# A change to a kernel

A Trainium2 kernel in raw Bass. Each change is traced through the code before it is run; then its result is given, and at the end why.

## The inputs

From the reference program:

~~~python
kernel_name = 'mk_xattn_ffn_d1_seqx_r2_6e24f9'
~~~

The reference program's inputs, by name, type and shape:

~~~text
x: float32 [16, 512, 1024]
ctx_512: float32 [16, 512, 256]
L0_xattn_Wc: float32 [1024, 1024]
L0_xattn_bc: float32 [1024]
L0_ffn_gate_kernel: float32 [1024, 32]
L0_ffn_gate_proj: float32 [32, 1024, 384]
L0_ffn_up_proj: float32 [32, 1024, 384]
L0_ffn_down_proj: float32 [32, 384, 1024]
~~~

## The kernel

This version passes the check below. Parts that the changes do not touch are left out, as marked.

~~~python
import concourse.bass as bass
from concourse import mybir
from contextlib import ExitStack
F32 = mybir.dt.float32
F32R = mybir.dt.float32r
BF16 = mybir.dt.bfloat16
I32 = mybir.dt.int32
U32 = mybir.dt.uint32
ALU = mybir.AluOpType
ACT = mybir.ActivationFunctionType
AX = mybir.AxisListType
P = 128
EPS = 1e-5
TOP_K = 8
HEAD_DIM = 64
GROUP_HEADS = 4
# ... lines 17 to 21 left out
def wait(eng, sem, value):
    if isinstance(value, int) and value <= 0:
        return
    eng.wait_ge(sem, value)
class Chain:
    def __init__(self, eng, sem, before):
        self.eng, self.sem, self.before, self.n = eng, sem, before, 0
    def then(self, instruction):
        instruction.then_inc(self.sem, 1)
        self.n += 1
        self.eng.wait_ge(self.sem, self.before + self.n)
def moe_block(nc, x, ctx_in, Wc, bc, gate_w, gate_proj, up_proj, down_proj, out):
    B, S, D = x.shape
    CD = ctx_in.shape[2]
    E, _, M = gate_proj.shape
    T = B * S
    DC = D // P
    MC = M // P
    TC = ctx_in.shape[1] // P
    SC = S // P
    H = D // HEAD_DIM
    G = H // GROUP_HEADS
    HALF = 512
    NH = D // HALF
    TILES = T // P
# ... lines 47 to 53 left out
    SCHED_COLS = (MOST_TILES + 2 + P - 1) // P
# ... lines 55 to 64 left out
    with top:
        def sb(ctx, name, shape, dt):
            return ctx.enter_context(nc.sbuf_tensor(name, shape, dt))
        def sem(name):
            return top.enter_context(nc.semaphore(name))
        banks = [top.enter_context(nc.psum_tensor(f"bank{n}", [P, 512], F32)) for n in range(8)]
        ident = sb(top, "ident", [P, P], F32)
        slot_base = sb(top, "slot_base", [P, E], F32)
        expert_base = sb(top, "expert_base", [P, E], F32)
        attention_mem = ExitStack()
        with attention_mem:
# ... lines 76 to 78 left out
            before_bf = sb(attention_mem, "before_bf", [P, P], BF16)
            ones_bf = sb(attention_mem, "ones_bf", [P, P], BF16)
            gate_sb = sb(attention_mem, "gate_sb", [P, DC, E], F32)
# ... lines 82 to 84 left out
            setup_stage(nc, sb, sem, banks, Wc, bc, gate_w, xn_dram, table, out, ident, ident_r, before_bf,
                        ones_bf, gate_sb, bias_row, iota_e, token_id, slot_base, expert_base, WcT_hi, WcT_lo,
                        D=D, DC=DC, E=E, T=T, TABLE_ROWS=TABLE_ROWS)
            x_t = [sb(attention_mem, f"x_t{n}", [P, D], F32) for n in range(SC)]
            xn = sb(attention_mem, "xn", [P, D], F32)
            xq = sb(attention_mem, "xq", [P, H, 2, HEAD_DIM], F32R)
            qT = [sb(attention_mem, f"qT{n}", [P, H, P], F32R) for n in range(2)]
# ... lines 92 to 94 left out
            kT_swapped = sb(attention_mem, "kT_swapped", [P, G, 512], F32R)
# ... lines 96 to 104 left out
            x2 = sb(attention_mem, "x2", [P, D], F32)
            xn2 = sb(attention_mem, "xn2", [P, D], F32)
            xn2T = sb(attention_mem, "xn2T", [P, DC, P], F32)
# ... lines 108 to 121 left out
            logits = sb(attention_mem, "logits", [P, E], F32)
# ... lines 123 to 131 left out
            chosen = sb(attention_mem, "chosen", [P, E], BF16)
            pos = sb(attention_mem, "pos", [P, E], F32)
            slot_i = sb(attention_mem, "slot_i", [P, TOP_K], I32)
            entry = sb(attention_mem, "entry", [P, TOP_K, 2], I32)
            S_BANK, PT_BANK, O_BANK, MISC = banks[0:2], banks[2:4], banks[4:6], banks[6:8]
# ... lines 137 to 142 left out
            xn_ready, xq_hi_ready, xq_ready, xbias_ready = sem("xn_ready"), sem("xq_hi_ready"), sem("xq_ready"), sem("xbias_ready")
            qt_done, qt_copied = sem("qt_done"), sem("qt_copied")
            vhi_ready, vlo_ready, kt_done = sem("vhi_ready"), sem("vlo_ready"), sem("kt_done")
            kt_copied, kts_copied = sem("kt_copied"), sem("kts_copied")
            scores_done, max_ready, exp_ready = sem("scores_done"), sem("max_ready"), sem("exp_ready")
            inverse_turned = sem("inverse_turned")
            inverse_stored, inverse_wide, onorm_ready = sem("inverse_stored"), sem("inverse_wide"), sem("onorm_ready")
            inverse_ready = sem("inverse_ready")
# ... lines 151 to 156 stand in the diff
            xt2_done, xt2_copied, router_done, logits_copied = sem("xt2_done"), sem("xt2_copied"), sem("router_done"), sem("logits_copied")
            top_ready, topexp_ready, chosen_ready, rank_done = sem("top_ready"), sem("topexp_ready"), sem("chosen_ready"), sem("rank_done")
            rank_copied, entry_ready = sem("rank_copied"), sem("entry_ready")
            fence = {n: sem(f"fence_{n}") for n in ("dve", "pool", "sp")}
            BACK_STEPS = 12
            AHEAD = 3
# ... lines 163 to 182 stand in the diff
                    else:
                        self.next_b, self.next_s = b + 1, 0
            def all_tiles(eng, tile):
                for s in range(SC):
                    tile(Tile(0, s))
                with eng.Fori(1, B - 1) as b:
                    for s in range(SC):
# ... lines 190 to 202 stand in the diff
                def store(j):
                    sp.wait_ge(x2_ready, 2 * j + 2)
                    sp.dma_start(out[bass.ds(j * P, P), :], x2[:, :]).then_inc(x2_stored, 16)
                    sp.wait_ge(xn2_ready, j + 1)
                    sp.dma_start(xn_dram[bass.ds(j * P, P), :], xn2[:, :]).then_inc(xn2_stored, 16)
                def load_ctx(b):
                    wait(sp, vlo_ready, G * b)
                    sp.dma_start(ctx_sb[:, :, :], ctx_v[:, bass.ds(b, 1), :, :].rearrange("p b c d -> p (b c) d")
                                 ).then_inc(ctx_loaded, 16)
                def load_x(i, s):
                    wait(sp, x2_ready, 2 * (i - SC) + 2)
                    sp.dma_start(x_t[s][:, :], x_rows[bass.ds(i * P, P), :]).then_inc(x_in[s], 16)
                def hold(semaphore, value):
                    sp.wait_ge(semaphore, value)
                    sp.sem_inc(fence["sp"], 1)
# ... lines 218 to 249 left out
            def _(pool):
                def hold(semaphore, value):
                    if isinstance(value, int) and value <= 0:
                        return
                    pool.wait_ge(semaphore, value)
                    pool.sem_inc(fence["pool"], 1)
                def factors(f, mv, scale, chain, before, signal):
# ... lines 257 to 259 left out
                    def step(instruction):
                        nonlocal count
                        instruction.then_inc(chain, 1)
                        count += 1
                        hold(chain, count)
                    step(pool.tensor_scalar(column(VAR), mv[:, 1:2], EPS, None, ALU.add))
                    step(pool.tensor_scalar(column(ROOT).bitcast(I32), column(VAR).bitcast(I32), -0.5, ROOT_SEED, ALU.mult, ALU.add))
                    at, to, grown = ROOT, ROOT2, 1.0
                    for n in range(NEWTON_STEPS):
                        step(pool.tensor_scalar(column(ERR), column(at), column(at), column(VAR), ALU.mult, ALU.mult))
                        step(pool.tensor_scalar(column(to), column(ERR), -3.0 * grown * grown, column(at), ALU.add, ALU.mult))
                        at, to, grown = to, at, -2.0 * grown ** 3
                    pool.tensor_scalar(column(SCALE), column(at), scale / grown, None, ALU.mult).then_inc(signal, 1)
                    pool.tensor_scalar(column(SHIFT), mv[:, 0:1], column(at), -scale / grown, ALU.mult, ALU.mult).then_inc(signal, 1)
                def factors1(i):
# ... lines 275 to 284 stand in the diff
                    hold(xn2_ready, j)
                    factors(ln2, mv2, 1.0, pool2_chain, FACTOR_STEPS * j, ln2_ready)
                def normalise_out(i, g):
                    n = G * i + g
                    hold(osum_ready, 2 * n + 2)
                    hold(inverse_wide, 32 * n + 32)
                    hold(otlo_ready, n)
                    pool.tensor_tensor(o_norm[:, :, :], o_sum[:, :, :], inv_wide[g % 2][:, :, :], ALU.mult
                                       ).then_inc(onorm_ready, 1)
                def scatter(j, ks):
                    if ks[0] == 0:
                        hold(entry_ready, j + 1)
                    for k in ks:
                        pool.indirect_dma_start(
                            out=table, out_offset=bass.IndirectOffsetOnAxis(ap=slot_i[:, k:k + 1], axis=0),
                            in_=entry[:, k, :], in_offset=None, bounds_check=TABLE_ROWS - 1, oob_is_err=True,
# ... lines 301 to 325 stand in the diff
                def normalise1(i, s):
                    act.wait_ge(ln1_ready, 2 * i + 2)
                    wait(act, xq_ready, i)
                    act.activation(xn[:, :], x_t[s][:, :], ACT.Identity, bias=ln1[:, SHIFT:SHIFT + 1], scale=ln1[:, SCALE:SCALE + 1]
                                   ).then_inc(xn_ready, 1)
                def queries_hi(i):
                    act.wait_ge(xn_ready, i + 1)
                    wait(act, qt_done, 4 * i)
                    act.activation(xq[:, :, 0, :], xn[:, :].rearrange("p (h d) -> p h d", d=HEAD_DIM), ACT.Copy
# ... lines 335 to 341 stand in the diff
                    wait(act, pv_done, G * (SC * b - 1) + g + 1)
                    act.activation(v[:, :, g, 0, :], ctx_sb[:, :, g * HEAD_DIM:(g + 1) * HEAD_DIM], ACT.Copy
                                   ).then_inc(vhi_ready, 1)
                def copy_keys(b, g):
                    act.wait_ge(kt_done, G * b + g + 1)
                    act.activation(kT[:, g, :], O_BANK[g % 2][:, :], ACT.Copy).then_inc(kt_copied, 1)
                def exponent(i, h):
                    act.wait_ge(max_ready, H * i + h + 1)
                    wait(act, pt_done, H * i + h - 3)
# ... lines 351 to 354 left out
                def copy_probs_hi(i, h):
                    g, k = divmod(h, GROUP_HEADS)
                    act.wait_ge(pt_done, H * i + h + 1)
                    if k == 0:
                        wait(act, pv_done, G * i + g - 1)
                    act.activation(pT_hi[g % 2][:, :, k, :], PT_BANK[h % 2][:, :].rearrange("p (c t) -> p c t", c=TC),
                                   ACT.Copy).then_inc(pthi_copied, 1)
                def copy_out_low(i, g):
                    act.wait_ge(pv_done, G * i + g + 1)
                    wait(act, osum_ready, 2 * (G * i + g))
# ... lines 365 to 371 stand in the diff
                    act.wait_ge(ln2_ready, 2 * j + 2)
                    wait(act, xn2_stored, 16 * j)
                    wait(act, xt2_done, 2 * j)
                    act.activation(xn2[:, :], x2[:, :], ACT.Identity, bias=ln2[:, SHIFT:SHIFT + 1], scale=ln2[:, SCALE:SCALE + 1]
                                   ).then_inc(xn2_ready, 1)
                def copy_xn2(j, n):
# ... lines 378 to 384 stand in the diff
                    wait(act, entry_ready, j)
                    act.activation(top_e[:, :], top_v[:, :], ACT.Exp, bias=neg_top[:, :], accum_out=top_s[:, :]
                                   ).then_inc(topexp_ready, 1)
                def tile(t):
                    i = t.i
                    for h in range(H):
                        copy_probs_hi(i, h)
                        if h + AHEAD < H:
                            exponent(i, h + AHEAD)
                        elif t.next:
                            exponent(i + 1, h + AHEAD - H)
                        if h in OUT_SUM and (t.back1 or not OUT_SUM[h][0]):
# ... lines 397 to 419 stand in the diff
                queries_hi(0)
                copy_keys(0, 0)
                copy_keys(0, 1)
                for n in range(4):
                    copy_queries(0, 0, n)
# ... lines 425 to 438 stand in the diff
                    dve.bn_stats(bn[:, n, :], rows[:, n * HALF:(n + 1) * HALF]).then_inc(sum_chain, 1)
                    if n == 1:
# ... lines 441 to 443 left out
                def statistics1(i, s, n):
                    if n == 0:
                        dve.wait_ge(x_in[s], (i - s) * (16 // SC) + 16)
                        wait(dve, ln1_ready, 2 * i)
                    statistics(n, ln1_chain, 2 * i, bn1, mv1, x_t[s], stats1)
                def values_lo(b, g):
# ... lines 450 to 460 stand in the diff
                                      ).then_inc(max_ready, 1)
                def invert(i, g):
                    heads = slice(GROUP_HEADS * g, GROUP_HEADS * (g + 1))
                    dve.wait_ge(exp_ready, H * i + GROUP_HEADS * (g + 1))
                    dve.reciprocal(row_inv[:, heads], row_sum[:, heads]).then_inc(inverse_ready, 1)
                    dve.wait_ge(inverse_ready, G * i + g + 1)
                    wait(dve, inverse_stored, 64 * (G * i + g - 1))
# ... lines 468 to 473 left out
                def sum_out(i, g):
                    dve.wait_ge(olow_copied, G * i + g + 1)
                    wait(dve, onorm_ready, G * i + g)
                    for r in range(2):
                        hi, low = (o.rearrange("p (a two t) -> p a two t", two=2, t=P)[:, :, r, :]
                                   for o in (O_BANK[g % 2][0:HEAD_DIM, :], o_low[:, :]))
                        dve.tensor_tensor(o_sum[HEAD_DIM * r:HEAD_DIM * (r + 1), :, :], hi, low, ALU.add).then_inc(osum_ready, 1)
                def split_out_lo(i, g):
                    dve.wait_ge(othi_ready, G * i + g + 1)
                    dve.tensor_tensor(oT_lo[:, 2 * g:2 * g + 2, :], o_norm[:, :, :], oT_hi[:, 2 * g:2 * g + 2, :].bitcast(F32),
                                      ALU.subtract).then_inc(otlo_ready, 1)
                def residual(j, n, s):
                    cols = slice(n * HALF, (n + 1) * HALF)
                    dve.wait_ge(wo_done, NH * j + n + 1)
                    if n == 0:
# ... lines 489 to 495 stand in the diff
                    dve.wait_ge(x2_ready, 2 * j + n + 1)
# ... lines 497 to 503 stand in the diff
                    dve.sem_inc(fence["dve"], 1)
                    chain.then(dve.max(top_v[:, :], logits[:, :]))
                    dve.tensor_scalar(neg_top[:, :], top_v[:, 0:1], -1.0, None, ALU.mult).then_inc(top_ready, 1)
                    chain.then(dve.max_index(top_i[:, :], top_v[:, :], logits[:, :]))
                    chain.then(dve.tensor_copy(top_f[:, :], top_i[:, :]))
                    assert chain.n == 3
                def mark(j):
# ... lines 511 to 532 stand in the diff
                    chain.then(dve.tensor_scalar(token_id[:, :], token_id[:, :], float(P), None, ALU.add))
                    dve.wait_ge(topexp_ready, j + 1)
                    chain.then(dve.reciprocal(top_inv[:, :], top_s[:, :]))
                    chain.then(dve.tensor_scalar(entry[:, :, 1].bitcast(F32), top_e[:, :], top_inv[:, :], None, ALU.mult))
                    dve.sem_inc(entry_ready, 1)
                    assert chain.n == 4
# ... lines 539 to 574 stand in the diff
                            statistics2(i - 1, STATS2.index(h))
                dve.memset(row_inv[:, :], 0.0)
                for n in range(2):
# ... lines 578 to 611 stand in the diff
                    pe.wait_ge(vlo_ready, G * b + g + 1)
                    wait(pe, osum_ready, 2 * (G * (SC * b - 1) + g + 1))
                    for c in range(TC):
                        last = nc.tensor.transpose(O_BANK[g % 2][:, c * P:(c + 1) * P].bitcast(F32R),
                                                   v[:, c, g, :, :].rearrange("p two d -> p (two d)"), ident_r[:, :])
                    last.then_inc(kt_done, 1)
                def scores(b, s, i, h):
                    g = h // GROUP_HEADS
                    if h % 4 == 0:
                        pe.wait_ge(qt_copied, 4 * i + h // 4 + 1)
# ... lines 622 to 628 left out
                def transpose_probs(i, h):
                    pe.wait_ge(exp_ready, H * i + h + 1)
                    wait(pe, ptlo_copied, H * i + h - 1)
                    for c in range(TC):
                        last = nc.tensor.transpose(PT_BANK[h % 2][:, c * P:(c + 1) * P], probs[h % 4][:, c * P:(c + 1) * P],
                                                   ident[:, :])
                    last.then_inc(pt_done, 1)
                def values(b, s, i, g, cs):
                    if cs[0] == 0:
# ... lines 638 to 644 left out
                        if keys is not None:
                            pe.wait_ge(kt_copied, keys)
                            pe.wait_ge(kts_copied, 2 * keys)
                    for c in cs:
                        for p in (pT_hi, pT_lo):
                            last = nc.tensor.matmul(O_BANK[g % 2][:, :], v[:, c, g, :, :].rearrange("p two d -> p (two d)"),
                                                    p[g % 2][:, c, :, :].rearrange("p h t -> p (h t)"),
                                                    start=(c == 0 and p is pT_hi), stop=(c == TC - 1 and p is pT_lo))
# ... lines 653 to 688 stand in the diff
                    for h in range(H):
                        if h + AHEAD < H:
                            scores(t.b, t.s, i, h + AHEAD)
                        elif t.next:
                            scores(t.next_b, t.next_s, i + 1, h + AHEAD - H)
                        transpose_probs(i, h)
                        if h >= 4:
                            values(t.b, t.s, i, h // 4 - 1, (h % 4,))
# ... lines 697 to 716 stand in the diff
                    transpose_queries(0, n)
# ... lines 718 to 731 stand in the diff
                       SCHED_COLS=SCHED_COLS, TABLE_PAD=TABLE_PAD, LEAST_TILES=LEAST_TILES)
        experts_stage(nc, sb, sem, banks, sched_row, tiles_over, xn_dram, table, gate_proj, up_proj, down_v, out,
                      T=T, D=D, DC=DC, M=M, MC=MC, E=E, TABLE_PAD=TABLE_PAD, MOST_TILES=MOST_TILES, LEAST_TILES=LEAST_TILES)
def setup_stage(nc, sb, sem, banks, Wc, bc, gate_w, xn_dram, table, out, ident, ident_r, before_bf, ones_bf, gate_sb,
                bias_row, iota_e, token_id, slot_base, expert_base, WcT_hi, WcT_lo, *, D, DC, E, T, TABLE_ROWS):
# ... lines 737 to 739 left out
    with mem:
# ... lines 741 to 801 left out
        def _(pe):
            pe.wait_ge(ident_made, 1)
            pe.wait_ge(wc_loaded, 16)
            for k, (c, n) in enumerate(GROUPS):
                if k >= 2:
                    pe.wait_ge(wct_lo, k - 1)
                for m in range(4):
                    last = nc.tensor.transpose(banks[k % 2][:, m * P:(m + 1) * P], Wc_sb[:, 4 * n + m, c * P:(c + 1) * P],
                                               ident[:, :])
                last.then_inc(wct_done, 1)
def schedule_stage(nc, sb, sem, slot_base, expert_base, sched_dram, sched_row, tiles_over, *, T, E, SCHED_COLS, TABLE_PAD,
# ... lines 813 to 816 left out
    with mem:
# ... lines 818 to 835 left out
        mark = sb(mem, "mark", [P, 2, E], F32)
        mark0 = sb(mem, "mark0", [P, 2, E], F32)
        index = sb(mem, "index", [P, SCHED_COLS], F32)
# ... lines 839 to 939 left out
def experts_stage(nc, sb, sem, banks, sched_row, tiles_over, xn_dram, table, gate_proj, up_proj, down_v, out, *,
                  T, D, DC, M, MC, E, TABLE_PAD, MOST_TILES, LEAST_TILES):
    Q = SLOT_ROWS // P
    NH = D // 512
    OUT_GROUPS = Q * NH
    QUAD = 32
# ... lines 946 to 952 left out
    with mem:
# ... lines 954 to 973 left out
        D_BANK = (banks[6:8], banks[0:2], banks[2:4], banks[6:8])
# ... lines 975 to 999 left out
            def hold(semaphore, value):
                sp.wait_ge(semaphore, value)
                sp.sem_inc(fence["sp"], 1)
# ... lines 1003 to 1069 left out
            def hold(semaphore, value):
                if isinstance(value, int) and value <= 0:
                    return
                pool.wait_ge(semaphore, value)
                pool.sem_inc(fence["pool"], 1)
# ... lines 1075 to 1086 left out
            def scatter(t):
                hold(entry_kept, 16 * 2 * KQ * (t + 1))
                hold(scattered, 16 * Q * t)
                for q in range(Q):
                    hold(left_ready, Q * t + q + 1)
                    hold(right_ready, Q * t + q + 1)
                    pool.indirect_dma_start(
                        out=out, out_offset=bass.IndirectOffsetOnAxis(ap=entry_now[:, q, 0:1], axis=0),
                        in_=rows_out[:, q, :], in_offset=None, bounds_check=T + SLOT_ROWS - 1, oob_is_err=True,
                        compute_op=ALU.add).then_inc(scattered, 16)
# ... lines 1097 to 1326 left out
def kernel(**inputs):
# ... lines 1328 to 1333 left out
    for name in _INS:
        a = _np.ascontiguousarray(inputs[name])
        arrays[f"in_{name}"] = a
        args.append(nc.dram_tensor(f"in_{name}", a.shape, _mybir.dt.from_np(a.dtype), kind="ExternalInput").ap())
    B, S, D = inputs["x"].shape
# ... lines 1339 to 1342 left out
~~~

## The check

Each version is built for the chip and then run in the instruction-level simulator with its race detector on. The run must end, and the outputs must be finite and agree with the reference within bounds. A version can fail by a data race, a semaphore race, a deadlock, NaN or inf, wrong values, a read of memory that it has not written, or a refusal by the build. The simulator fills memory that was never written with NaN and refuses most reads of bytes that still belong to an earlier tile.

## Change 1, to the kernel above

~~~diff
--- before.py
+++ after.py
@@ -151,6 +151,7 @@
             pt_done, pthi_copied, ptlo_copied = sem("pt_done"), sem("pthi_copied"), sem("ptlo_copied")
             pv_done, olow_copied, osum_ready = sem("pv_done"), sem("olow_copied"), sem("osum_ready")
             othi_ready, otlo_ready = sem("othi_ready"), sem("otlo_ready")
+            out_read = sem("out_read")
             wo_done, x2_ready, back_chain, stats2 = sem("wo_done"), sem("x2_ready"), sem("back_chain"), sem("stats2")
             ln2_chain = sem("ln2_chain")
             pool2_chain, ln2_ready, xn2_ready = sem("pool2_chain"), sem("ln2_ready"), sem("xn2_ready")
@@ -163,20 +164,24 @@
             INVERT = {4 * g + 2: g for g in range(G)}
             OUT_SUM = {0: (1, 2), 4: (1, 3), 8: (0, 0), 12: (0, 1)}
             OUT_SPLIT = {h + 1: back_group for h, back_group in OUT_SUM.items()}
-            PROJECT = {1: ((0, 0, 2),), 2: ((0, 2, 4),), 3: ((0, 4, 6),), 4: ((1, 0, 2),), 5: ((1, 2, 5),),
-                       6: ((0, 6, 8),), 7: ((1, 5, 8),)}
-            NEXT_STATS, NEXT_NORM, NEXT_SPLIT, NEXT_QUERIES = (1, 2), 5, 6, (9, 10, 11, 12)
-            RESIDUAL, STATS2, NORM2, TRANSPOSE2, ROUTER = (7, 8), (8, 9), 12, (13, 14), 15
-            CHOOSE, RANKS, PLACE = (0, 1), 3, (3, 5)
-            SCATTERS = {7: (0,), 8: (1,), 9: (2,), 12: (3,), 13: (4,), 14: (5,), 15: (6, 7)}
-            FIRST_TILE_VALUES, FIRST_TILE_KEYS = {0: 2, 4: 3}, {2: 2, 6: 3}
-            LAST_TILE_VALUES, LAST_TILE_KEYS = {8: 0, 12: 1}, {10: 0, 14: 1}
+            PROJECT = {0: (1, 0, 1, 2), 1: (1, 0, 2, 3), 2: (1, 0, 3, 4), 3: (1, 0, 4, 5), 4: (1, 0, 5, 6), 7: (1, 0, 6, 8),
+                       8: (1, 1, 0, 2), 9: (1, 1, 2, 3), 10: (1, 1, 3, 4), 11: (1, 1, 4, 5), 12: (1, 1, 5, 6), 13: (1, 1, 6, 7),
+                       14: (1, 1, 7, 8), 15: (0, 0, 0, 1)}
+            NEXT_STATS, NEXT_FACTORS, NEXT_NORM, NEXT_SPLIT, NEXT_QUERIES, NEXT_BIAS = (1, 2), 2, 6, 7, (10, 11, 12, 13), 8
+            RESIDUAL, STATS2 = (9, 15), (11, 15)
+            FACTORS2, NORM2, TRANSPOSE2, ROUTER, CHOOSE, MARK, TOP_EXP = 0, 3, (4, 5), 6, 7, (11, 13), 8
+            RANKS, TAKE_RANKS, PLACE, ENTER = 1, 2, 3, 5
+            SCATTERS = {6: 0, 7: 1, 9: 2, 10: 3, 11: 4, 12: 5, 13: 6, 14: 7}
+            VALUES = {0: 2, 4: 3}, {8: 0, 12: 1}
+            KEYS = {1: 2, 5: 3}, {9: 0, 13: 1}
+            LAST = TILES - 1
             class Tile:
                 def __init__(self, b, s):
                     self.b, self.s, self.i = b, s, b * SC + s
                     known = isinstance(b, int)
                     self.back1 = not (known and self.i < 1)
                     self.back2 = not (known and self.i < 2)
+                    self.back3 = not (known and self.i < 3)
                     self.next = not (known and self.i == TILES - 1)
                     if s < SC - 1:
                         self.next_b, self.next_s = b, s + 1
@@ -190,13 +195,19 @@
                         tile(Tile(b, s))
                 for s in range(SC):
                     tile(Tile(B - 1, s))
-            def values_and_keys_at(t, h):
+            def groups_at(t, h, plan):
                 due = []
-                if t.s == 0:
-                    due += [(t.b, plan[h], plan is FIRST_TILE_VALUES) for plan in (FIRST_TILE_VALUES, FIRST_TILE_KEYS) if h in plan]
-                if t.s == SC - 1 and t.next:
-                    due += [(t.b + 1, plan[h], plan is LAST_TILE_VALUES) for plan in (LAST_TILE_VALUES, LAST_TILE_KEYS) if h in plan]
+                if t.s == 0 and h in plan[0]:
+                    due.append((t.b, plan[0][h]))
+                if t.s == SC - 1 and t.next and h in plan[1]:
+                    due.append((t.b + 1, plan[1][h]))
                 return due
+            def is_last(j):
+                return isinstance(j, int) and j == LAST
+            def projected(j, n):
+                return S_BANK[0] if is_last(j) and n == 1 else MISC[n]
+            def turned(j, n):
+                return (S_BANK[1], PT_BANK[0])[n] if is_last(j) else MISC[1]
             block = attention_mem.enter_context(nc.Block())
             @block.sync
             def _(sp):
@@ -275,10 +286,12 @@
                     hold(stats1, i + 1)
                     hold(xn_ready, i)
                     factors(ln1, mv1, HEAD_DIM ** -0.5, pool1_chain, FACTOR_STEPS * i, ln1_ready)
-                def queries_lo(i, s):
+                def queries_lo(i):
                     hold(xq_hi_ready, i + 1)
                     pool.tensor_tensor(xq[:, :, 1, :], xn[:, :].rearrange("p (h d) -> p h d", d=HEAD_DIM),
                                        xq[:, :, 0, :].bitcast(F32), ALU.subtract).then_inc(xq_ready, 1)
+                def add_bias(i, s):
+                    hold(xn_ready, i + 1)
                     pool.tensor_tensor(x_t[s][:, :], x_t[s][:, :], bias_row[:, :], ALU.add).then_inc(xbias_ready, 1)
                 def factors2(j):
                     hold(stats2, j + 1)
@@ -301,25 +314,31 @@
                         ).then_inc(table_written, 16)
                 def tile(t):
                     for h in range(H):
+                        if h in SCATTERS and t.back3:
+                            hold(pthi_copied, H * t.i + h + 1)
+                            scatter(t.i - 3, (SCATTERS[h],))
                         if h in OUT_SUM and (t.back1 or not OUT_SUM[h][0]):
                             normalise_out(t.i - OUT_SUM[h][0], OUT_SUM[h][1])
-                        if h == 2 and t.next:
+                        if h == FACTORS2 and t.back2:
+                            factors2(t.i - 2)
+                        if h == NEXT_FACTORS and t.next:
                             factors1(t.i + 1)
-                        if h == 6 and t.next:
-                            queries_lo(t.i + 1, t.next_s)
-                        if h in SCATTERS and t.back2:
-                            hold(pthi_copied, H * t.i + h + 1)
-                            scatter(t.i - 2, SCATTERS[h])
-                        if h == 10 and t.back1:
-                            factors2(t.i - 1)
+                        if h == NEXT_SPLIT and t.next:
+                            queries_lo(t.i + 1)
+                        if h == NEXT_BIAS and t.next:
+                            add_bias(t.i + 1, t.next_s)
                 factors1(0)
-                queries_lo(0, 0)
+                queries_lo(0)
+                add_bias(0, 0)
                 all_tiles(pool, tile)
                 for g in (G - 2, G - 1):
-                    normalise_out(TILES - 1, g)
-                scatter(TILES - 2, range(TOP_K))
-                factors2(TILES - 1)
-                scatter(TILES - 1, range(TOP_K))
+                    normalise_out(LAST, g)
+                factors2(LAST - 1)
+                scatter(LAST - 2, (0, 1, 2))
+                factors2(LAST)
+                scatter(LAST - 2, range(3, TOP_K))
+                scatter(LAST - 1, range(TOP_K))
+                scatter(LAST, range(TOP_K))
                 pool.wait_ge(table_written, 16 * TOP_K * TILES)
             @block.scalar
             def _(act):
@@ -335,7 +354,7 @@
                                    ).then_inc(xq_hi_ready, 1)
                 def copy_queries(i, s, n):
                     act.wait_ge(qt_done, 4 * i + n + 1)
-                    act.activation(qT[s % 2][:, 4 * n:4 * n + 4, :], MISC[n % 2][:, :].rearrange("p (h t) -> p h t", h=4),
+                    act.activation(qT[s % 2][:, 4 * n:4 * n + 4, :], MISC[0][:, :].rearrange("p (h t) -> p h t", h=4),
                                    ACT.Copy).then_inc(qt_copied, 1)
                 def values_hi(b, g):
                     act.wait_ge(ctx_loaded, 16 * b + 16)
@@ -365,7 +384,9 @@
                     act.activation(o_low[:, :], O_BANK[g % 2][HEAD_DIM:P, :], ACT.Copy).then_inc(olow_copied, 1)
                 def split_out_hi(i, g):
                     act.wait_ge(onorm_ready, G * i + g + 1)
-                    if g == 0:
+                    if g < G - 1:
+                        wait(act, out_read, (G - 1) * (i - 1) + g + 1)
+                    else:
                         wait(act, wo_done, NH * i)
                     act.activation(oT_hi[:, 2 * g:2 * g + 2, :], o_norm[:, :, :], ACT.Copy).then_inc(othi_ready, 1)
                 def normalise2(j):
@@ -378,7 +399,7 @@
                     act.wait_ge(xt2_done, 2 * j + n + 1)
                     if n == 0:
                         wait(act, router_done, j)
-                    act.activation(xn2T[:, 4 * n:4 * n + 4, :], MISC[n][:, :].rearrange("p (c t) -> p c t", c=4),
+                    act.activation(xn2T[:, 4 * n:4 * n + 4, :], turned(j, n)[:, :].rearrange("p (c t) -> p c t", c=4),
                                    ACT.Copy).then_inc(xt2_copied, 1)
                 def top_exponent(j):
                     act.wait_ge(top_ready, j + 1)
@@ -397,23 +418,22 @@
                             copy_out_low(i - OUT_SUM[h][0], OUT_SUM[h][1])
                         if h in OUT_SPLIT and (t.back1 or not OUT_SPLIT[h][0]):
                             split_out_hi(i - OUT_SPLIT[h][0], OUT_SPLIT[h][1])
-                        for b, g, is_values in values_and_keys_at(t, h):
-                            if is_values:
-                                values_hi(b, g)
-                            else:
-                                copy_keys(b, g)
-                        if h == CHOOSE[0] and t.back2:
-                            top_exponent(i - 2)
+                        for b, g in groups_at(t, h, VALUES):
+                            values_hi(b, g)
+                        for b, g in groups_at(t, h - 1, KEYS):
+                            copy_keys(b, g)
+                        if h == NORM2 and t.back2:
+                            normalise2(i - 2)
+                        if h in TRANSPOSE2 and t.back2:
+                            copy_xn2(i - 2, TRANSPOSE2.index(h))
                         if h == NEXT_NORM and t.next:
                             normalise1(i + 1, t.next_s)
                         if h == NEXT_SPLIT and t.next:
                             queries_hi(i + 1)
+                        if h == TOP_EXP and t.back2:
+                            top_exponent(i - 2)
                         if h in NEXT_QUERIES and t.next:
                             copy_queries(i + 1, t.next_s, NEXT_QUERIES.index(h))
-                        if h == NORM2 and t.back1:
-                            normalise2(i - 1)
-                        if h in TRANSPOSE2 and t.back1:
-                            copy_xn2(i - 1, TRANSPOSE2.index(h))
                 values_hi(0, 0)
                 values_hi(0, 1)
                 normalise1(0, 0)
@@ -425,14 +445,15 @@
                 for h in range(AHEAD):
                     exponent(0, h)
                 all_tiles(act, tile)
-                top_exponent(TILES - 2)
                 for g in (G - 2, G - 1):
-                    copy_out_low(TILES - 1, g)
-                    split_out_hi(TILES - 1, g)
-                normalise2(TILES - 1)
-                for n in range(2):
-                    copy_xn2(TILES - 1, n)
-                top_exponent(TILES - 1)
+                    copy_out_low(LAST, g)
+                for g in (G - 2, G - 1):
+                    split_out_hi(LAST, g)
+                for j in (LAST - 1, LAST):
+                    normalise2(j)
+                    for n in range(2):
+                        copy_xn2(j, n)
+                    top_exponent(j)
             @block.vector
             def _(dve):
                 def statistics(n, sum_chain, before, bn, mv, rows, signal):
@@ -450,11 +471,11 @@
                     dve.wait_ge(vhi_ready, G * b + g + 1)
                     dve.tensor_tensor(v[:, :, g, 1, :], ctx_sb[:, :, g * HEAD_DIM:(g + 1) * HEAD_DIM],
                                       v[:, :, g, 0, :].bitcast(F32), ALU.subtract).then_inc(vlo_ready, 1)
-                def copy_keys_swapped(b, g):
-                    dve.wait_ge(kt_copied, G * b + g + 1)
-                    for to, at in ((0, HEAD_DIM), (HEAD_DIM, 0)):
-                        dve.tensor_copy(kT_swapped[to:to + HEAD_DIM, g, :], O_BANK[g % 2][at:at + HEAD_DIM, :]
-                                        ).then_inc(kts_copied, 1)
+                def copy_keys_swapped(b, g, half):
+                    dve.wait_ge(kt_done, G * b + g + 1)
+                    to, at = ((0, HEAD_DIM), (HEAD_DIM, 0))[half]
+                    dve.tensor_copy(kT_swapped[to:to + HEAD_DIM, g, :], O_BANK[g % 2][at:at + HEAD_DIM, :]
+                                    ).then_inc(kts_copied, 1)
                 def maximum(i, h):
                     dve.wait_ge(scores_done, H * i + h + 1)
                     dve.tensor_reduce(neg_max[:, h:h + 1], S_BANK[h % 2][:, :], AX.X, ALU.max, negate=True
@@ -489,7 +510,7 @@
                         dve.wait_ge(xbias_ready, j + 1)
                         wait(dve, x2_stored, 16 * j)
                         wait(dve, xn2_ready, j)
-                    dve.tensor_tensor(x2[:, cols], MISC[n][:, :], x_t[s][:, cols], ALU.add).then_inc(x2_ready, 1)
+                    dve.tensor_tensor(x2[:, cols], projected(j, n)[:, :], x_t[s][:, cols], ALU.add).then_inc(x2_ready, 1)
                 def statistics2(j, n):
                     if n == 0:
                         wait(dve, ln2_ready, 2 * j)
@@ -497,7 +518,7 @@
                     statistics(n, ln2_chain, 2 * j, bn2, mv2, x2, stats2)
                 def copy_logits(j):
                     dve.wait_ge(router_done, j + 1)
-                    dve.tensor_copy(logits[:, :], MISC[0][:, 0:E]).then_inc(logits_copied, 1)
+                    dve.tensor_copy(logits[:, :], turned(j, 0)[:, 0:E]).then_inc(logits_copied, 1)
                 def choose(j):
                     chain = Chain(dve, back_chain, BACK_STEPS * j)
                     dve.wait_ge(logits_copied, j + 1)
@@ -511,22 +532,26 @@
                     chain = Chain(dve, back_chain, BACK_STEPS * j + 3)
                     chain.then(dve.tensor_tensor(hot[:, :, :], top_f[:, :].unsqueeze(2).to_broadcast([P, TOP_K, E]),
                                                  iota_e[:, :].unsqueeze(1).to_broadcast([P, TOP_K, E]), ALU.is_equal))
+                    assert chain.n == 1
+                def choice(j):
                     with nc.allow_low_precision(reason="a sum of one 1 at most"):
                         dve.tensor_reduce(chosen[:, :], hot[:, :, :].rearrange("p k e -> p e k"), AX.X, ALU.add
                                           ).then_inc(chosen_ready, 1)
-                    assert chain.n == 1
-                def place(j):
+                def take_ranks(j):
                     chain = Chain(dve, back_chain, BACK_STEPS * j + 4)
                     dve.wait_ge(rank_done, j + 1)
-                    chain.then(dve.tensor_tensor(pos[:, :], MISC[1][:, 0:E], slot_base[:, :], ALU.add))
-                    chain.then(dve.tensor_tensor(slot_base[:, :], MISC[1][:, E:2 * E], slot_base[:, :], ALU.add))
+                    chain.then(dve.tensor_tensor(pos[:, :], turned(j, 0)[:, 0:E], slot_base[:, :], ALU.add))
+                    chain.then(dve.tensor_tensor(slot_base[:, :], turned(j, 0)[:, E:2 * E], slot_base[:, :], ALU.add))
                     dve.sem_inc(rank_copied, 1)
+                    assert chain.n == 2
+                def place(j):
+                    chain = Chain(dve, back_chain, BACK_STEPS * j + 6)
                     chain.then(dve.tensor_tensor(hot_pos[:, :, :], hot[:, :, :],
                                                  pos[:, :].unsqueeze(1).to_broadcast([P, TOP_K, E]), ALU.mult))
                     wait(dve, table_written, 16 * TOP_K * j)
                     with nc.allow_low_precision(reason="one whole number below 2 ** 24 and zeros, summed in float32"):
                         chain.then(dve.tensor_reduce(slot_i[:, :], hot_pos[:, :, :], AX.X, ALU.add))
-                    assert chain.n == 4
+                    assert chain.n == 2
                 def enter(j):
                     chain = Chain(dve, back_chain, BACK_STEPS * j + 8)
                     chain.then(dve.tensor_copy(entry[:, :, 0], token_id[:, :].to_broadcast([P, TOP_K])))
@@ -539,36 +564,40 @@
                 def tile(t):
                     i = t.i
                     for h in range(H):
-                        if h == CHOOSE[0] and t.back2:
-                            copy_logits(i - 2)
                         if h + AHEAD < H:
                             maximum(i, h + AHEAD)
                         elif t.next:
                             maximum(i + 1, h + AHEAD - H)
+                        for b, g in groups_at(t, h - 2, KEYS):
+                            copy_keys_swapped(b, g, 1)
                         if h in INVERT:
                             invert(i, INVERT[h])
-                        if t.back2:
-                            if h == CHOOSE[0]:
-                                choose(i - 2)
-                            if h == CHOOSE[1]:
-                                mark(i - 2)
                         copy_probs_lo(i, h)
                         if h in OUT_SUM and (t.back1 or not OUT_SUM[h][0]):
                             sum_out(i - OUT_SUM[h][0], OUT_SUM[h][1])
                         if h in OUT_SPLIT and (t.back1 or not OUT_SPLIT[h][0]):
                             split_out_lo(i - OUT_SPLIT[h][0], OUT_SPLIT[h][1])
-                        for b, g, is_values in values_and_keys_at(t, h):
-                            if is_values:
-                                values_lo(b, g)
-                            else:
-                                copy_keys_swapped(b, g)
-                        if t.back2:
-                            if h == PLACE[0]:
-                                place(i - 2)
-                            if h == PLACE[1]:
-                                enter(i - 2)
+                        for b, g in groups_at(t, h, VALUES):
+                            values_lo(b, g)
+                        for b, g in groups_at(t, h - 1, KEYS):
+                            copy_keys_swapped(b, g, 0)
+                        if t.back3:
+                            if h == TAKE_RANKS:
+                                take_ranks(i - 3)
+                            if h == PLACE:
+                                place(i - 3)
+                            if h == ENTER:
+                                enter(i - 3)
                         if h in NEXT_STATS and t.next:
                             statistics1(i + 1, t.next_s, NEXT_STATS.index(h))
+                        if t.back2:
+                            if h == CHOOSE:
+                                copy_logits(i - 2)
+                                choose(i - 2)
+                            if h == MARK[0]:
+                                mark(i - 2)
+                            if h == MARK[1]:
+                                choice(i - 2)
                         if t.back1 and h in RESIDUAL:
                             residual(i - 1, RESIDUAL.index(h), (t.s - 1) % SC)
                         if t.back1 and h in STATS2:
@@ -578,34 +607,36 @@
                     statistics1(0, 0, n)
                 values_lo(0, 0)
                 values_lo(0, 1)
-                copy_keys_swapped(0, 0)
-                copy_keys_swapped(0, 1)
+                for g in range(2):
+                    for half in range(2):
+                        copy_keys_swapped(0, g, half)
                 for h in range(AHEAD):
                     maximum(0, h)
                 all_tiles(dve, tile)
-                for step in (copy_logits, choose, mark, place, enter):
-                    step(TILES - 2)
                 for g in (G - 2, G - 1):
-                    sum_out(TILES - 1, g)
-                    split_out_lo(TILES - 1, g)
+                    sum_out(LAST, g)
+                for g in (G - 2, G - 1):
+                    split_out_lo(LAST, g)
+                for step in (take_ranks, place, enter):
+                    step(LAST - 2)
                 for n in range(2):
-                    residual(TILES - 1, n, SC - 1)
-                for n in range(2):
-                    statistics2(TILES - 1, n)
-                for step in (copy_logits, choose, mark, place, enter):
-                    step(TILES - 1)
+                    residual(LAST, n, SC - 1)
+                    statistics2(LAST, n)
+                for j in (LAST - 1, LAST):
+                    for step in (copy_logits, choose, mark, choice, take_ranks, place, enter):
+                        step(j)
             @block.tensor
             def _(pe):
                 def transpose_queries(i, n):
                     pe.wait_ge(xq_ready, i + 1)
-                    if n >= 2:
-                        pe.wait_ge(qt_copied, 4 * i + n - 1)
+                    if n >= 1:
+                        pe.wait_ge(qt_copied, 4 * i + n)
                     elif isinstance(i, int) and i == 1:
-                        pe.wait_ge(qt_copied, n + 3)
+                        pe.wait_ge(qt_copied, 4)
                     else:
-                        wait(pe, x2_ready, 2 * (i - 2) + n + 1)
+                        wait(pe, x2_ready, 2 * (i - 2) + 1)
                     for k in range(4):
-                        last = nc.tensor.transpose(MISC[n % 2][:, k * P:(k + 1) * P].bitcast(F32R),
+                        last = nc.tensor.transpose(MISC[0][:, k * P:(k + 1) * P].bitcast(F32R),
                                                    xq[:, 4 * n + k, :, :].rearrange("p two d -> p (two d)"), ident_r[:, :])
                     last.then_inc(qt_done, 1)
                 def transpose_keys(b, g):
@@ -653,36 +684,45 @@
                     if cs[-1] == TC - 1:
                         last.then_inc(pv_done, 1)
                 def project(j, n, cs):
-                    if cs[0] == 0:
-                        if not (isinstance(j, int) and j == TILES - 1):
-                            pe.wait_ge(qt_copied, 4 * (j + 1) + 3 + n)
-                        wait(pe, (logits_copied, rank_copied)[n], j)
+                    if cs[0] == 0 and n == 0:
+                        if is_last(j):
+                            pe.wait_ge(x2_ready, 2 * (j - 1) + 1)
+                        else:
+                            pe.wait_ge(qt_copied, 4 * (j + 2))
+                    elif cs[0] == 0 and not is_last(j):
+                        wait(pe, logits_copied, j)
                     for c in cs:
                         if c % 2 == 0:
                             pe.wait_ge(otlo_ready, G * j + c // 2 + 1)
                         for o, w in ((oT_hi, WcT_hi), (oT_hi, WcT_lo), (oT_lo, WcT_hi)):
-                            last = nc.tensor.matmul(MISC[n][:, :], o[:, c, :], w[:, c, n * HALF:(n + 1) * HALF],
+                            last = nc.tensor.matmul(projected(j, n)[:, :], o[:, c, :], w[:, c, n * HALF:(n + 1) * HALF],
                                                     start=(c == 0 and w is WcT_hi and o is oT_hi),
                                                     stop=(c == DC - 1 and o is oT_lo))
+                        if n == 1 and c % 2 == 1 and c < DC - 1:
+                            last.then_inc(out_read, 1)
                     if cs[-1] == DC - 1:
                         last.then_inc(wo_done, 1)
                 def transpose_xn2(j, n):
                     pe.wait_ge(xn2_ready, j + 1)
-                    if not (isinstance(j, int) and j >= TILES - 2):
-                        pe.wait_ge(qt_copied, 4 * (j + 2) + 3 + n)
+                    if n == 1 and not is_last(j):
+                        pe.wait_ge(xt2_copied, 2 * j + 1)
+                    elif n == 0 and not is_last(j):
+                        wait(pe, rank_copied, j)
                     for k in range(4):
                         c = 4 * n + k
-                        last = nc.tensor.transpose(MISC[n][:, k * P:(k + 1) * P], xn2[:, c * P:(c + 1) * P], ident[:, :])
+                        last = nc.tensor.transpose(turned(j, n)[:, k * P:(k + 1) * P], xn2[:, c * P:(c + 1) * P], ident[:, :])
                     last.then_inc(xt2_done, 1)
                 def router(j):
                     pe.wait_ge(xt2_copied, 2 * j + 2)
                     for c in range(DC):
-                        last = nc.tensor.matmul(MISC[0][:, 0:E], xn2T[:, c, :], gate_sb[:, c, :], start=(c == 0), stop=(c == DC - 1))
+                        last = nc.tensor.matmul(turned(j, 0)[:, 0:E], xn2T[:, c, :], gate_sb[:, c, :], start=(c == 0), stop=(c == DC - 1))
                     last.then_inc(router_done, 1)
                 def ranks(j):
                     pe.wait_ge(chosen_ready, j + 1)
-                    nc.tensor.matmul(MISC[1][:, 0:E], before_bf[:, :], chosen[:, :], start=True, stop=True)
-                    nc.tensor.matmul(MISC[1][:, E:2 * E], ones_bf[:, :], chosen[:, :], start=True, stop=True
+                    if not (isinstance(j, int) and j >= LAST - 1):
+                        pe.wait_ge(x2_ready, 2 * (j + 1) + 2)
+                    nc.tensor.matmul(turned(j, 0)[:, 0:E], before_bf[:, :], chosen[:, :], start=True, stop=True)
+                    nc.tensor.matmul(turned(j, 0)[:, E:2 * E], ones_bf[:, :], chosen[:, :], start=True, stop=True
                                      ).then_inc(rank_done, 1)
                 def tile(t):
                     i = t.i
@@ -697,20 +737,19 @@
                         elif t.back1:
                             last_b, last_s = (t.b, t.s - 1) if t.s else (t.b - 1, SC - 1)
                             values(last_b, last_s, i - 1, G - 1, (h,))
-                        for b, g, is_values in values_and_keys_at(t, h):
-                            if not is_values:
-                                transpose_keys(b, g)
-                        if h == RANKS and t.back2:
-                            ranks(i - 2)
-                        if t.back1:
-                            for n, c0, c1 in PROJECT.get(h, ()):
-                                project(i - 1, n, list(range(c0, c1)))
+                        for b, g in groups_at(t, h, KEYS):
+                            transpose_keys(b, g)
+                        if h == RANKS and t.back3:
+                            ranks(i - 3)
+                        if h in PROJECT and (t.back1 or not PROJECT[h][0]):
+                            back, n, c0, c1 = PROJECT[h]
+                            project(i - back, n, list(range(c0, c1)))
+                        if h in TRANSPOSE2 and t.back2:
+                            transpose_xn2(i - 2, TRANSPOSE2.index(h))
+                        if h == ROUTER and t.back2:
+                            router(i - 2)
                         if h in NEXT_QUERIES and t.next:
                             transpose_queries(i + 1, NEXT_QUERIES.index(h))
-                        if h in TRANSPOSE2 and t.back1:
-                            transpose_xn2(i - 1, TRANSPOSE2.index(h))
-                        if h == ROUTER and t.back1:
-                            router(i - 1)
                 transpose_keys(0, 0)
                 transpose_keys(0, 1)
                 for n in range(4):
@@ -718,14 +757,19 @@
                 for h in range(AHEAD):
                     scores(0, 0, 0, h)
                 all_tiles(pe, tile)
-                ranks(TILES - 2)
-                values(B - 1, SC - 1, TILES - 1, G - 1, range(TC))
+                values(B - 1, SC - 1, LAST, G - 1, range(TC))
+                ranks(LAST - 2)
+                project(LAST, 0, list(range(1, 4)))
+                project(LAST, 1, list(range(0, 4)))
                 for n in range(NH):
-                    project(TILES - 1, n, list(range(DC)))
-                for n in range(2):
-                    transpose_xn2(TILES - 1, n)
-                router(TILES - 1)
-                ranks(TILES - 1)
+                    project(LAST, n, [4, 5])
+                for n in range(NH):
+                    project(LAST, n, [6, 7])
+                for j in (LAST - 1, LAST):
+                    for n in range(2):
+                        transpose_xn2(j, n)
+                    router(j)
+                    ranks(j)
         sched_row = sb(top, "sched_row", [1, SCHED * SCHED_WORDS], I32)
         tiles_over = sb(top, "tiles_over", [P, 1], I32)
         schedule_stage(nc, sb, sem, slot_base, expert_base, sched_dram, sched_row, tiles_over, T=T, E=E,
~~~

### Trace

1. Hunks in order.
- New semaphore `out_read`.
- Schedule tables rewritten: `PROJECT`, `RESIDUAL (9,15)`, `TRANSPOSE2 (4,5)`, `ROUTER 6`, `KEYS {1:2,5:3},{9:0,13:1}`, `SCATTERS`; `back3` added.
- `groups_at`, `projected` (`MISC[n]`, `S_BANK[0]` for last with `n == 1`), `turned` (`MISC[1]`; `S_BANK[1]`/`PT_BANK[0]` for last).
- Pool: `add_bias` split from `queries_lo`, waits on `xn_ready`; scatters at i-3; epilogue reordered.
- ACT: `copy_queries` reads `MISC[0]`; `split_out_hi` waits `out_read`; `copy_xn2` reads `turned`; `copy_keys` at h-1 of `KEYS`.
- DVE: `copy_keys_swapped` split by half, its wait changed from `kt_copied` to `kt_done`; `residual`, `copy_logits`, `take_ranks` change banks; `choice`, `take_ranks` split out; loop and epilogue reordered.
- PE: `transpose_queries` into `MISC[0]`; new waits in `project`, `transpose_xn2`, `ranks`; `out_read` increments; epilogue.

Shapes: `range(H)` covers h=15 and four query groups, so H=16, G=4, D=1024, DC=8, NH=2.

2. `copy_keys_swapped` against `copy_keys`. Both read `O_BANK[g % 2]`. ACT: `act.wait_ge(kt_done, G * b + g + 1)` then `act.activation(kT[:, g, :], O_BANK[g % 2][:, :], ACT.Copy)`, all 128 partitions. DVE before: `dve.wait_ge(kt_copied, G * b + g + 1)`, so DVE began after ACT had finished. DVE now: `dve.wait_ge(kt_done, G * b + g + 1)`, the same count ACT waits on. Half 0 has `(to, at) = (0, HEAD_DIM)` and reads partitions 64..127; half 1 reads 0..63. Does anything else order the two readers?

3. Prologue, b=0, g=0. PE runs `transpose_keys(0, 0)` and raises `kt_done` to 1. ACT order: `values_hi(0,0)`, `values_hi(0,1)`, `normalise1(0,0)`, `queries_hi(0)`, `copy_keys(0,0)`, `copy_keys(0,1)`. DVE order: `statistics1(0,0,n)`, `values_lo(0,0)`, `values_lo(0,1)`, then `copy_keys_swapped(0, 0, 0)`. The DVE waits met so far are `x_in`, `vhi_ready` ≥ 1 and ≥ 2, the statistics chain, and `kt_done` ≥ 1. `vhi_ready` comes from ACT instructions earlier than `copy_keys`, so it does not put DVE after the ACT read. ACT's waits before `copy_keys(0,0)` are `ln1_ready` ≥ 2 (Pool, after `stats1`), `xn_ready` ≥ 1 and `kt_done` ≥ 1. `stats1` precedes the DVE key copies, and `kt_done` depends on `vlo_ready`, also earlier. Neither engine waits on the other's read of bank 4, and the same holds for g=1 on bank 5.

4. Is a read against a read a fault? The Trainium skill, "PSUM — Partial Sum Buffer", states that any two different engines on one bank and 32-partition quadrant at once raise `PSUM_COLLISION`, a ScalarE read with a VectorE read included, and that colliding readers get wrong data. ACT covers all four quadrants; each DVE half covers two of them. The pair is an unordered PSUM bank conflict, present in the prologue on every schedule.

5. The same pair in the loop, tile 0 (s=0), g=2. PE transposes at h=1 (`kt_done` → 3). ACT `copy_keys(0,2)` comes at h=2 after `copy_probs_hi(0,2)` and `exponent(0,5)`. DVE half 0 comes at h=2 after `copy_probs_lo(0,2)`, whose waits are left out; at most they reach `pthi_copied` for h=2, which precedes ACT's `copy_keys`. Again unordered. Half 1 at h=3 follows `maximum(0,6)`, whose `scores` waits are left out. For the last tile of a batch, `KEYS[1]` at h=9 and 13 repeats the pattern. The PE overwrite that follows is guarded by `kt_copied` and `kts_copied ≥ 2 * keys`; two increments per group remain, so the counts agree.

6. `out_read` counts. `project(j,1,…)` increments at c=1,3,5: three per tile. `split_out_hi(i,g)` for g<3 waits `3*(i-1)+g+1`; i=1, g=0 needs 1, given by `project(0,1,[0,1])` at tile 1, h=8. ACT's split is at tile 1, h=9. PE h=8 needs `otlo_ready` ≥ 1 and `logits_copied` ≥ 0, both met. g=1 at h=13 needs c=3, done at h=10. g=2 (i-1, at h=1 of the next tile) needs c=5 from h=12 earlier. g=3 waits `wo_done ≥ 2i`. n=0 reads of those chunks are earlier matmuls, which complete in order. Closed.

7. `MISC[0]` cycle. `project(i,0,[0])` at h=15 waits `qt_copied ≥ 4*(i+2)`: for i=0 that is 8, all four copies of tile 1, made at h=10..13. It needs `otlo_ready ≥ 4i+1`, from h=9. Chunks 1..5 run at h=0..4, needing g=1 (h=13) and g=2 (DVE h=1); chunks 6,7 at h=7 after g=3 at h=5. `residual(i-1,0)` reads at h=9. `transpose_queries(i+1,0)` at h=10 waits `x2_ready ≥ 2*(i-1)+1`, that residual. Later n wait `qt_copied ≥ 4i+n`. At the last tile `project(LAST,0,[0])` waits `x2_ready ≥ 2*(LAST-1)+1`. No gap found.

8. `MISC[1]` cycle in tile i. `ranks(i-3)` at h=1 waits `x2_ready ≥ 2(i-2)+2`, the residual read at h=15 before. `take_ranks` at h=2; `transpose_xn2(i-2,0)` waits `rank_copied ≥ i-2`; n=1 waits `xt2_copied ≥ 2j+1`; `router` waits `2j+2`; `copy_logits` at h=7; `project(i-1,1,…)` at h=8 waits `logits_copied ≥ i-1`. At tile 2, `transpose_xn2(0,0)` waits on `rank_copied` 0, so nothing, but `xn2_ready ≥ 1` descends through `ln2_ready` and `stats2` from `residual(0,1)`. In the epilogue `ranks(LAST-1)` follows `chosen_ready`, after `copy_logits`. Each link holds.

9. `back_chain`. Per j: choose 3, mark 1, take_ranks 2, place 2, enter 4 = 12. Order on DVE: enter(i-3) at h=5 ends at 12(i-2), choose(i-2) at h=7 starts there, mark at h=11, take_ranks at the next h=2. Monotone. `choice` reads `hot` after `mark`'s chain wait.

10. `add_bias` writes `x_t[s]` after `xn_ready ≥ i+1`, so after `normalise1` read it; the statistics reads precede that through `ln1_ready`. `residual` still waits `xbias_ready`. `normalise2(i-2)` at h=3 and `residual(i-1,0)` at h=9 (`xn2_ready ≥ i-1`) fit. Scatters of i-3 start at h=6 after `enter` at h=5; `place(j)` waits `table_written ≥ 128j`, finished at h=14 of the tile before. SP's loop order is left out.

11. Epilogue deadlock check. Pool `factors2(LAST-1)` needs only `statistics2` from tile LAST h=15; `factors2(LAST)` needs DVE `statistics2(LAST,1)`, which precedes `place(LAST-1)`, the waiter on the remaining scatters. No cycle appears. `S_BANK[0]` reuse follows `otlo_ready` of the last tile's group 1, which descends from the last `exponent`.

12. Weighing. The bank rotations, counts and chains close. The one open fault is step 3: ACT and DVE read `O_BANK[0]` on shared quadrants with only `kt_done` in common, in the prologue, before any other changed code runs, and again at each key group. The forecast is that the run stops on this PSUM bank conflict as a data race.

Verdict before the run: it fails with a data race (chance of passing: 14 in 100).

### Result

The version failed with a data race.

~~~text
PsumBankConflict: PSUM bank conflict (core 0): Activation READ(bank4) and the earlier DVE READ(bank4) both use PSUM bank 4, partitions 0-31, and nothing orders them: the earlier instruction is DVE instruction #29 and engine Activation is only synchronized with DVE instructions through #26.
Prior Instruction I-5208 : DVE TensorCopy wait:S[kt_done]>=1 out=[dt.float32r@kT_swapped_set+131072:[[2048, 64], [1, 512]]] in=[dt.float32@bank4_set:[[512, 64], [1, 512]]]  update:S[kts_copied]++1
Current Instruction I-3123 : ACT Activation wait:S[kt_done]>=1 out=[dt.float32r@kT_set:[[2048, 128], [1, 512]]] in=[dt.float32@bank4_set:[[512, 128], [1, 512]], 0, 1, 0] func=ActivationFunctionType.Copy  update:S[kt_copied]++1
~~~

## Trying a fix

Step 3 found this. The message's earlier read is `copy_keys_swapped` half 1 of group 0: partitions 0-63 of bank 4, written to partition 64 up. ACT's `copy_keys` is the current one. Both wait only for `kt_done` ≥ 1; DVE's wait must be for `kt_copied`.

~~~diff
--- before.py
+++ after.py
@@ -473,5 +473,5 @@
                                       v[:, :, g, 0, :].bitcast(F32), ALU.subtract).then_inc(vlo_ready, 1)
                 def copy_keys_swapped(b, g, half):
-                    dve.wait_ge(kt_done, G * b + g + 1)
+                    dve.wait_ge(kt_copied, G * b + g + 1)
                     to, at = ((0, HEAD_DIM), (HEAD_DIM, 0))[half]
                     dve.tensor_copy(kT_swapped[to:to + HEAD_DIM, g, :], O_BANK[g % 2][at:at + HEAD_DIM, :]
~~~

`kt_copied` is raised by the ACT read, so both DVE halves follow it, in the prologue and in the loop. ACT's `copy_keys` comes at the head of DVE's first half, and the maximum its preceding `exponent` needs is issued earlier on DVE, so no cycle shows. The two `kts_copied` increments stay. What remains is a hidden second fault, mainly in the left-out SP order with the later `xn2_ready`. Chance of passing: 88 in 100.

The patched version passed the check.

The run confirms, in the simulator, that ordering DVE after ACT removes the conflict; the patched version was not run on a chip. The patch cures the fault. It gives up only DVE's early start beside ACT's read; the split halves and the new schedule stay. "DVE's wait must be for `kt_copied`" is too strong: `copy_keys` waiting for both `kts_copied` increments would order the pair too, untried. The SP risk was a guess at left-out lines.

## Why change 1 failed

The rule that decides the case comes from the Trainium skill, "PSUM — Partial Sum Buffer": two engines may not touch one bank and 32-partition quadrant at once, even when both only read. Before the change, `dve.wait_ge(kt_copied, G * b + g + 1)` held DVE back until ACT's activation had completed. On a chip the harm comes when the reads overlap: that page reports `PSUM_COLLISION`, status 1004 and wrong data for colliding readers (not run here).

The trace in hindsight. Steps 2 to 4 decided it, and they hold on the point that matters: a moved wait left two reads of one bank and quadrant unordered. Four details elsewhere are wrong. Step 3's list of ACT's waits omits `ctx_loaded` in `values_hi`, which SP raises and which orders nothing here. Step 7's later query waits are `qt_copied ≥ 4*(i+1)+n`, since the call is for i+1. Step 11's "only" omits `hold(xn2_ready, j)` in `factors2`, which the earlier `normalise2` meets. Step 12's "before any other changed code runs" is unsupported, since nothing holds Pool's changed `add_bias(0, 0)` behind these reads. The message names half 1, where step 3 followed half 0 first; step 4 covered both. Step 5 rested on the left-out waits of `copy_probs_lo` and `scores`, step 10 on SP's left-out loop, step 11 on an inferred chain for `S_BANK[0]`. The patched version passes in the simulator, which supports the conclusions of steps 6 to 11 there. The loop pair of step 5 is the same fault, and the patched line orders it too.

To carry over. When a change moves a PSUM reader's wait from another reader's semaphore to the matmul's, check whether ScalarE and VectorE now read one bank and quadrant with nothing between them; two reads collide as well.
